# A change to a kernel

A Trainium2 kernel in raw Bass. Each change is traced through the code before it is run; then its result is given, and at the end why.

## The inputs

From the reference program:

~~~python
kernel_name = 'mk_decoder_preln_d1_seqx_r8_2adb53'
~~~

The reference program's inputs, by name, type and shape:

~~~text
x: float32 [32, 64, 512]
ctx_4096: float32 [32, 64, 512]
pos_BxS2: int32 [32, 64]
mask_BxSxS2_ik0: int32 [32, 64, 64]
L0_attn_in_proj_w: float32 [512, 2048]
L0_attn_conv_w: float32 [1024, 4]
L0_attn_conv_b: float32 [1024]
L0_attn_x_proj_w: float32 [64, 1024]
L0_attn_dt_proj_w: float32 [1024, 32]
L0_attn_dt_bias: float32 [1024]
L0_attn_A_log: float32 [1024, 16]
L0_attn_D_param: float32 [1024]
L0_attn_out_proj_w: float32 [512, 1024]
L0_attn_dt_ln_w: float32 [32]
L0_attn_B_ln_w: float32 [16]
L0_attn_C_ln_w: float32 [16]
L0_xattn_Wq: float32 [512, 4096]
L0_xattn_Wk: float32 [512, 1024]
L0_xattn_Wv: float32 [512, 1024]
L0_xattn_Wo: float32 [4096, 512]
L0_ffn_A_w: float32 [512, 512]
L0_ffn_B_w: float32 [512, 512]
L0_ffn_Wq_w: float32 [16, 512]
L0_ffn_keys: float32 [64, 16]
~~~

## The kernel

This version passes the check below. Parts that the changes do not touch are left out, as marked.

~~~python
from contextlib import ExitStack
import numpy as np
import concourse.bass as bass
from concourse import mybir
F32 = mybir.dt.float32
I32 = mybir.dt.int32
U32 = mybir.dt.uint32
BF16 = mybir.dt.bfloat16
F32R = mybir.dt.float32r
ALU = mybir.AluOpType
ACT = mybir.ActivationFunctionType
AX = mybir.AxisListType
P = 128
BATCH, SEQ, E = 32, 64, 512
NTOK = BATCH * SEQ
T = 512
NBLK = NTOK // T
TT = T // P
NB = T // SEQ
KE = E // P
DIN, NS, KC, R = 1024, 16, 4, 32
DT_TILES = DIN // P
SSM = R + 2 * NS
HEADS, KVH, D = 32, 8, 128
PAIRS = HEADS // 2
# ... lines 26 to 28 left out
LN_EPS, RMS_EPS = 1e-5, 1e-6
NCH = 4
# ... lines 31 to 37 left out
        self.sem = ctx.enter_context(nc.semaphore(name))
        self.per = per
    def upto(self, block, index):
        return block * self.per + (index + 1 + LEAD)
class Chain:
    def __init__(self, eng, stage, block):
        self.eng, self.stage, self.block, self.n = eng, stage, block, 0
# ... lines 45 to 47 left out
    def wait(self):
        self.eng.wait_ge(self.stage.sem, self.stage.upto(self.block, self.n - 1))
    def end(self):
        assert self.n == self.stage.per, (self.n, self.stage.per)
def build(nc, a, out):
    ctx = ExitStack()
    with ctx:
        start = {}
        def sb(name, shape, dt=F32):
            start[name] = -(-nc.sbuf_base // 32) * 32
            return ctx.enter_context(nc.sbuf_tensor(name, shape, dt))
# ... lines 59 to 69 left out
        xc = sb("xc", [P, DT_TILES, T])
# ... lines 71 to 75 left out
        hs = sb("hs", [P, NCH, CW])
# ... lines 77 to 86 left out
        pz = sb("pz", [P, TT, 2, P])
        oT = sb("oT", [P, 2, T])
        cosT = sb("cosT", [P, T])
        sinT = sb("sinT", [P, T])
# ... lines 91 to 105 stand in the diff
        posi = sb("posi", [P, TT], I32)
        posf = sb("posf", [P, 2, TT])
        posu = sb("posu", [P, TT], U32)
        stats = sb("stats", [P, TT, 6])
        mv = sb("mv", [P, TT, 2])
# ... lines 111 to 117 stand in the diff
        negm = sb("negm", [P, TT])
        gs = sb("gs", [P, TT])
        xn = dt[:, 0:TT, :]
        h2 = hs[:, :, :].rearrange("p c w -> p (c w)").rearrange("p (t e) -> p t e", e=E)
# ... lines 122 to 134 left out
        ctxT2 = over("ctxT_hi", [P, KE, T], "xm", 0), over("ctxT_lo", [P, KE, T], "xc", 0)
# ... lines 136 to 139 left out
        wo2 = [(over(f"wo_hi{p}", [P, CW], "bc", p * CW), over(f"wo_lo{p}", [P, CW], "xc", (KE + 2 * p) * T))
               for p in range(2)]
        acc = pb("acc", [P, TT, 512])
# ... lines 143 to 150 left out
        def stage(name, per):
            return Stage(nc, ctx, name, per)
        s_const = sem("const_loaded")
# ... lines 154 to 171 left out
        ln1 = stage("ln1_variance", 1)
        ln1r = stage("ln1_rstd", 1)
        ln1n = stage("ln1_done", TT)
        ln1t = stage("ln1_transposed", KE)
        xnr = stage("xnT_ready", KE)
        inx = stage("in_proj_x", DT_TILES)
        cv0 = stage("conv_tap_last", DT_TILES)
        cv = stage("conv_done", DT_TILES)
# ... lines 180 to 189 stand in the diff
        spe = stage("softplus_exp", NCH)
        spl = stage("softplus_ln", NCH)
        spd = stage("softplus_done", NCH)
        ur = stage("u_ready", NCH)
# ... lines 194 to 200 stand in the diff
        hcd = stage("state_times_c", NS * NCH)
        yad = stage("y_added", NS * NCH)
        pid = stage("pos_index_ready", 1)
        rot = stage("rotary_transposed", 1)
        rop = stage("rotary_ready", 1)
        ac0 = stage("acc_cleared", 1)
        qd = stage("q_done", PAIRS)
        kd = stage("k_done", KVH)
        vd = stage("v_done", KVH)
        qrd = stage("q_swapped", PAIRS)
        krd = stage("k_swapped", KVH)
        qt1 = stage("q_times_cos", PAIRS)
        qt2 = stage("q_times_sin", PAIRS)
        kt1 = stage("k_times_cos", KVH)
        kt2 = stage("k_times_sin", KVH)
        qrdy = stage("q_ready", PAIRS)
        krdy = stage("k_ready", KVH)
        vrdy = stage("v_ready", KVH)
        sd = stage("scores_done", PAIRS)
        srd = stage("scores_read", PAIRS)
        scf = stage("scores_prefilled", PAIRS)
        smx = stage("scores_max", PAIRS)
        exd = stage("exp_done", PAIRS)
        rcp = stage("sum_inverted", PAIRS)
        prdy = stage("probs_ready", PAIRS)
        ptd = stage("probs_transposed", PAIRS)
        ptr = stage("probsT_ready", PAIRS)
        pvd = stage("pv_done", PAIRS)
        ordy = stage("o_ready", PAIRS)
        wod = stage("wo_done", PAIRS)
        s_acth = sem("activations_hi")
        s_actl = sem("activations_lo")
        wqh = stage("wq_hi", PAIRS)
        wqs = stage("wq_split", PAIRS)
        woh = stage("wo_hi", PAIRS)
        wos = stage("wo_split", PAIRS)
        wkh = stage("wk_hi", KVH)
        wks = stage("wk_split", KVH)
# ... lines 239 to 241 left out
        ln3r = stage("ln3_rstd", 1)
        ln3n = stage("ln3_done", TT)
        ln3t = stage("ln3_transposed", KE)
        x3r = stage("x3T_ready", KE)
        rqd = stage("router_q", 1)
        rqr = stage("router_q_ready", 1)
        rsd = stage("router_scores", 1)
        rmd = stage("router_max", 1)
        rex = stage("router_exp", 1)
        awd = stage("a_proj", TT)
        zgd = stage("z_gated", TT)
        zgt = stage("z_transposed", KE)
# ... lines 254 to 264 left out
        ln2r = stage("ln2_rstd", 1)
# ... lines 266 to 293 left out
        def hold(eng):
            eng.sem_inc(s_hold, 1)
        def lead(eng, *stages):
            for s in stages:
                eng.sem_inc(s.sem if isinstance(s, Stage) else s, LEAD)
# ... lines 299 to 304 left out
        def steps(eng, one):
            with eng.Fori(0, NS // 2 - 1) as jj:
                one(jj, 0, False)
                one(jj, 1, False)
            one(NS // 2 - 1, 0, True)
# ... lines 310 to 316 stand in the diff
                eng.dma_start(wa[:, at % 2, :], src).then_inc(s_wa[at % 2], 16)
            def load_wa_j(i, at, jj, p, src):
                eng.wait_ge(wad, wa_base(i) + jj * 2 + (at + p + LEAD - 1))
                eng.dma_start(wa[:, p, :], src).then_inc(s_wa[p], 16)
            def load_wb(i, at, src):
                eng.wait_ge(wbd, wb_base(i) + at + (LEAD - 1))
                eng.dma_start(wb[:, at % 2, :], src).then_inc(s_wb[at % 2], 16)
# ... lines 324 to 326 left out
            lead(eng, s_out)
            eng.dma_start(xm[:, :, :], a["x"][0]).then_inc(s_x, 16)
            for n in range(W_DT):
# ... lines 330 to 332 left out
                if n == 0:
                    for dst, src in consts:
                        eng.dma_start(dst[...], src).then_inc(s_const, 16)
            def one(i, mamba, attn, nxt):
# ... lines 337 to 343 left out
                if mamba:
                    eng.wait_ge(sstr.sem, sstr.upto(i, 0))
                    eng.dma_start(scr[i].rearrange("c n t -> (c n) t"), ssmT[R:SSM, :]).then_inc(s_bcw, 16)
                    eng.wait_ge(s_bcw, i * 16 + 16)
                    for n in range(2):
                        eng.wait_ge(hcd.sem, hcd.upto(i, -1))
# ... lines 350 to 364 left out
                if nxt:
                    eng.wait_ge(ln1n.sem, ln1n.upto(i, TT - 1))
# ... lines 367 to 371 left out
                def step(jj, p, tail):
                    if attn:
                        if not tail:
                            load_wa_j(i, z_uses + 2, jj, p, a["wq"][jj * 2 + (2 + p)])
                            if p == 0:
                                eng.wait_ge(kd.sem, kd.upto(blk, jj))
                                eng.dma_start(wk[:, :, :], a["wk"][jj + 1]).then_inc(s_wk, 16)
                            else:
                                eng.wait_ge(vd.sem, vd.upto(blk, jj))
# ... lines 381 to 383 left out
                    if mamba and not tail:
                        eng.wait_ge(hcd.sem, hcd.upto(i, NCH * (p + 1) - 1) + jj * (2 * NCH))
# ... lines 386 to 388 left out
                if mamba:
                    eng.wait_ge(pid.sem, pid.upto(i, -1))
# ... lines 391 to 397 left out
                if mamba:
                    eng.wait_ge(kd.sem, kd.upto(i, -1))
                    hold(eng)
                    eng.wait_ge(vd.sem, vd.upto(i, -1))
                    hold(eng)
# ... lines 403 to 406 left out
                    hold(eng)
# ... lines 408 to 419 left out
                if attn:
                    eng.wait_ge(outr.sem, outr.upto(blk, 0))
                    eng.dma_start(out[blk], xn).then_inc(s_out, 16)
            iterations(eng, one)
# ... lines 424 to 430 stand in the diff
            G.affine_select(out=ident[:, :], in_=ident[:, :], compare_op=ALU.not_equal, fill=1.0, base=0,
                            pattern=[[-1, P]], channel_multiplier=1).then_inc(s_ident, 1)
            G.memset(mhalf[:, :], -0.5).then_inc(s_init, 1)
            G.memset(dA[:, :, :], 0.0).then_inc(s_init, 1)
            G.memset(pz[:, :, :, :], 0.0).then_inc(s_init, 1)
            G.memset(zeros[:, :].bitcast(F32), 0.0).then_inc(s_init, 1)
            eng.wait_ge(s_init, 4)
            def rstd(blk, variance, done, n):
                eng.wait_ge(variance.sem, variance.upto(blk, 0))
# ... lines 440 to 447 stand in the diff
                    G.tensor_tensor(two[1], raw, two[0].bitcast(F32), ALU.subtract).then_inc(both.sem, 1)
                def split_wq(jj, o):
                    p = o % 2
                    eng.wait_ge(s_wa[p], (wa_half(i) + (o // 2 + 1) + jj) * 16)
                    eng.wait_ge(qd.sem, qd.upto(i - 1, o - 2) + jj * 2)
                    hold(eng)
                    split(wa[:, p, :], [x[:, :] for x in wq2[p]], wqh, wqs, lambda s: s.upto(0, o) + jj * 2)
                    eng.wait_ge(wqs.sem, wqs.upto(0, o) + jj * 2)
                    eng.sem_inc(wad, 1)
                def split_wo(jj, o):
                    p = o % 2
                    eng.wait_ge(s_wb[p], (wb_half(i) + (o // 2 + 1) + jj) * 16)
                    eng.wait_ge(wod.sem, wod.upto(i - 1, o - 2) + jj * 2)
                    hold(eng)
                    split(wb[:, p, :], [x[:, :] for x in wo2[p]], woh, wos, lambda s: s.upto(0, o) + jj * 2)
                    eng.wait_ge(wos.sem, wos.upto(0, o) + jj * 2)
                    eng.sem_inc(wbd, 1)
                def split_wk(g):
                    eng.wait_ge(s_wk, (i - 1) * (16 * KVH) + g * 16 + 16)
                    eng.wait_ge(kd.sem, kd.upto(i - 1, -1) + g)
                    hold(eng)
                    split(wk[:, :, :], [x[:, :, :] for x in wk2], wkh, wks, lambda s: s.upto(0, 0) + g)
# ... lines 470 to 476 left out
                def step(jj, p, tail):
                    for c in range(NCH):
                        if c == 0:
                            eng.wait_ge(s_bc[p], i * (8 * NS) + jj * 16 + 16)
                        if p == 0:
                            eng.wait_ge(ur.sem, ur.upto(i, c))
                        eng.wait_ge(yad.sem, yad.upto(i, NCH * (p - 1) + c) + jj * (2 * NCH))
                        G.tensor_tensor(
                            hs[:, c, :].rearrange("p (d t) -> p d t", t=T), u[:, 2 * c:2 * c + 2, :],
                            bc[:, p, 0:1, :].to_broadcast([P, 2, T]), ALU.mult).then_inc(inr.sem, 1)
                if mamba:
                    steps(eng, step)
                else:
                    eng.wait_ge(yad.sem, yad.upto(i - 1, NS * NCH - 1))
# ... lines 491 to 496 left out
                if attn:
                    rstd(i - 1, ln3, ln3r, TT)
                if nxt:
                    rstd(i + 1, ln1, ln1r, TT)
                if mamba:
                    if attn:
                        eng.wait_ge(wod.sem, wod.upto(i - 1, PAIRS - 1))
                    eng.wait_ge(pid.sem, pid.upto(i, 0))
                    hold(eng)
                    for t in range(TT):
                        eng.indirect_dma_start(
                            out=tab[:, t, :], out_offset=None, in_=a["rotary"],
                            in_offset=bass.IndirectOffsetOnAxis(ap=posu[:, t:t + 1], axis=0)).then_inc(s_tab, 16)
                    rstd(i, ln2, ln2r, TT)
# ... lines 511 to 520 stand in the diff
                    eng.wait_ge(done.sem, done.upto(b, k))
                    S.activation(to[:, k, :], banks(k), ACT.Copy).then_inc(ready.sem, 1)
            def convolve(b):
                for s in range(DT_TILES + 1):
                    if s < DT_TILES:
                        eng.wait_ge(inx.sem, inx.upto(b, s))
                        S.activation(xc[:, s, :], acc[:, s % 4, :], ACT.Identity, bias=chan[:, 0, s:s + 1],
                                     scale=cw[:, s, KC - 1:KC]).then_inc(cv0.sem, 1)
                    if s >= 1:
                        eng.wait_ge(cv.sem, cv.upto(b, s - 1))
                        S.activation(xc[:, s - 1, :], xc[:, s - 1, :], ACT.Silu).then_inc(xcr.sem, 1)
            evacuate(xnT, bank, ln1t, xnr, 0)
            convolve(0)
            def one(i, mamba, attn, nxt):
                blk = i - 1
                def swap_q(jj, o):
                    eng.wait_ge(qd.sem, qd.upto(blk, o) + jj * 2)
                    eng.wait_ge(qrdy.sem, qrdy.upto(blk, o - 1) + jj * 2)
                    S.activation(qr[0:64, :, :], pq[64:128, :, :], ACT.Copy)
                    S.activation(qr[64:128, :, :], pq[0:64, :, :], ACT.Copy).then_inc(qrd.sem, 1)
                def swap_k(g):
                    eng.wait_ge(kd.sem, kd.upto(blk, 0) + g)
                    eng.wait_ge(krdy.sem, krdy.upto(blk, -1) + g)
                    S.activation(kr[0:64, :], pk[64:128, 0, :], ACT.Copy, scale=float(D) ** -0.5)
                    S.activation(kr[64:128, :], pk[0:64, 0, :], ACT.Copy,
                                 scale=float(D) ** -0.5).then_inc(krd.sem, 1)
                def evac_v(g):
                    eng.wait_ge(vd.sem, vd.upto(blk, 0) + g)
                    eng.wait_ge(pvd.sem, pvd.upto(blk, -1) + g * 2)
                    S.activation(vt[:, :, :], pk[:, 1, :].rearrange("p (t d) -> p t d", d=D),
                                 ACT.Copy).then_inc(vrdy.sem, 1)
                def prefill(jj, o):
                    eng.wait_ge(exd.sem, exd.upto(blk, o - 1) + jj * 2)
                    S.activation(sc[:, :, :], zeros[:, :].rearrange("p (b k) -> p b k", k=SEQ), ACT.Copy,
                                 bias=MASKED).then_inc(scf.sem, 1)
                def exps(jj, o):
# ... lines 557 to 560 left out
                    ins.then_inc(exd.sem, 1)
                def evac_pt(jj, p):
                    eng.wait_ge(ptd.sem, ptd.upto(blk, p) + jj * 2)
                    eng.wait_ge(pvd.sem, pvd.upto(blk, p - 1) + jj * 2)
# ... lines 565 to 568 left out
                    ins.then_inc(ptr.sem, 1)
                def evac_o(jj, p):
                    eng.wait_ge(pvd.sem, pvd.upto(blk, p) + jj * 2)
                    eng.wait_ge(wod.sem, wod.upto(blk, p - 1) + jj * 2)
# ... lines 573 to 577 left out
                    ins.then_inc(ordy.sem, 1)
                def decay(jj, p, c):
                    eng.wait_ge(scd.sem, scd.upto(i, NCH * p + c - 2) + jj * (2 * NCH))
# ... lines 581 to 586 left out
                    ins.then_inc(dar.sem, 1)
# ... lines 588 to 609 left out
                if not mamba:
                    eng.wait_ge(s_ctx, blk * 16 + 16)
                    S.activation(ctxT2[0][:, :, :], ctxT[:, :, :], ACT.Copy).then_inc(s_acth, 1)
                    eng.wait_ge(yr.sem, yr.upto(blk, DT_TILES - 1))
                    eng.wait_ge(qTr.sem, qTr.upto(blk, KE - 1))
                    S.activation(qT2[0][:, :, :], qT[:, :, :], ACT.Copy).then_inc(s_acth, 1)
                if attn:
# ... lines 617 to 624 stand in the diff
                    S.activation(sinT[:, :], pq[:, 1, :], ACT.Copy).then_inc(rop.sem, 1)
# ... lines 626 to 634 stand in the diff
                        if s == 0 and attn and (not isinstance(i, int) or i > 1):
                            eng.wait_ge(s_out, blk * 16 + LEAD)
                        S.activation(dt[:, s, :], acc[:, s % 4, :], ACT.Relu,
                                     bias=chan[:, 1, s:s + 1]).then_inc(dtv.sem, 1)
# ... lines 639 to 642 left out
                if mamba:
                    eng.wait_ge(dtv.sem, dtv.upto(i, DT_TILES - 1))
                    for c in range(NCH):
                        S.activation(u[:, 2 * c:2 * c + 2, :], u[:, 2 * c:2 * c + 2, :], ACT.Exp,
                                     scale=-1.0).then_inc(spe.sem, 1)
                    for c in range(NCH):
                        eng.wait_ge(spe.sem, spe.upto(i, c))
                        S.activation(hs[:, c, :], u[:, 2 * c:2 * c + 2, :].rearrange("p d t -> p (d t)"),
                                     ACT.Ln, bias=1.0).then_inc(spl.sem, 1)
                    eng.wait_ge(yr.sem, yr.upto(i, -1))
                    for s in range(4):
                        eng.wait_ge(inz.sem, inz.upto(i, s))
                        S.activation(silu_z(s), acc[:, s % 4, :], ACT.Silu).then_inc(szr.sem, 1)
                    for c in range(NCH):
                        eng.wait_ge(ur.sem, ur.upto(i, c))
# ... lines 658 to 661 left out
                        ins.then_inc(y0r.sem, 1)
                    eng.wait_ge(inz.sem, inz.upto(i, DT_TILES - 1))
                    for s in range(4, DT_TILES):
                        S.activation(silu_z(s), acc[:, s % 4, :], ACT.Silu).then_inc(szr.sem, 1)
                steps(eng, step)
                if attn:
                    evacuate(x3T, lambda k: acc[:, k, :], ln3t, x3r, blk)
                if nxt:
                    eng.wait_ge(yr.sem, yr.upto(i, DT_TILES - 1))
                    evacuate(xnT, bank, ln1t, xnr, i + 1)
                if attn:
                    eng.wait_ge(rqd.sem, rqd.upto(blk, 0))
                    S.activation(rq, pq[0:RD, 0, :], ACT.Copy).then_inc(rqr.sem, 1)
                    eng.wait_ge(rmd.sem, rmd.upto(blk, 0))
                    for t in range(TT):
                        ins = S.activation(gex[:, t, :], pq[:, 1, t * EXPERTS:(t + 1) * EXPERTS], ACT.Exp,
# ... lines 678 to 681 left out
                if attn:
                    evacuate(zgT, bank, zgt, zgr, blk)
                if mamba:
                    evacuate(qT, lambda k: acc[:, k, :], ln2t, qTr, i)
# ... lines 686 to 692 stand in the diff
            eng.wait_ge(s_init, 4)
            eng.wait_ge(s_aneg, 1)
            V.tensor_scalar(aneg[:, :, :], aneg[:, :, :], -1.0, None, ALU.mult).then_inc(s_aneg, 1)
            def norm(ch, x, to, b, variance, rstd, done):
                for t in range(TT):
                    ch(V.bn_stats(stats[:, t, :], x[:, t, :]))
                for t in range(TT):
                    ch.wait()
                    hold(eng)
                    ch(V.bn_aggr(mv[:, t, :], stats[:, t, :]))
                ch.wait()
                V.tensor_scalar(ve[:, 0:TT], mv[:, :, 1], LN_EPS, None, ALU.add).then_inc(variance.sem, 1)
                eng.wait_ge(rstd.sem, rstd.upto(b, 0))
                for t in range(TT):
                    V.tensor_scalar(to[:, t, :], x[:, t, :], mv[:, t, 0:1], rs[:, t:t + 1], ALU.subtract,
                                    ALU.mult).then_inc(done.sem, 1)
            def norm_in(b):
                ch = Chain(eng, ch_n, b)
                eng.wait_ge(s_x, b * 16 + 16)
                eng.wait_ge(ln1t.sem, ln1t.upto(b, -1))
                norm(ch, xm, xn1, b, ln1, ln1r, ln1n)
                ch.end()
            def convolve(b):
                ch = Chain(eng, ch_c, b)
                for s in range(DT_TILES):
                    eng.wait_ge(cv0.sem, cv0.upto(b, s))
                    x3 = acc[:, s % 4, :].rearrange("p (b t) -> p b t", t=SEQ)
                    y3 = xc[:, s, :].rearrange("p (b t) -> p b t", t=SEQ)
                    for d in range(1, KC):
                        ins = V.scalar_tensor_tensor(
                            out=y3[:, :, d:SEQ], in0=x3[:, :, 0:SEQ - d], scalar=cw[:, s, KC - 1 - d:KC - d],
                            in1=y3[:, :, d:SEQ], op0=ALU.mult, op1=ALU.add)
                        if d < KC - 1:
                            ch(ins)
# ... lines 727 to 755 stand in the diff
                    e, l, v = u[:, two, :], hs[:, c, :].rearrange("p (d t) -> p d t", t=T), oT[:, :, :]
                    eng.wait_ge(spe.sem, spe.upto(i, c))
                    ch(V.tensor_scalar(v, e, 1.0, 1.0, ALU.add, ALU.subtract))
                    eng.wait_ge(spl.sem, spl.upto(i, c))
                    ch(V.scalar_tensor_tensor(out=l, in0=e, scalar=2.0 ** -24, in1=l, op0=ALU.is_gt,
                                              op1=ALU.mult))
                    ch.wait()
                    ch(V.tensor_tensor(e, e, v, ALU.subtract))
                    ch.wait()
                    ch(V.tensor_tensor(l, l, e, ALU.add))
                    ch.wait()
                    V.tensor_tensor(dt[:, two, :], dt[:, two, :], l, ALU.add).then_inc(spd.sem, 1)
                    eng.wait_ge(spd.sem, spd.upto(i, c))
                    V.tensor_tensor(u[:, two, :], dt[:, two, :], xc[:, two, :], ALU.mult).then_inc(ur.sem, 1)
            def scan(i, jj, p, c):
                at = jj * (2 * NCH)
                eng.wait_ge(inr.sem, inr.upto(i, NCH * p + c) + at)
                eng.wait_ge(dar.sem, dar.upto(i, NCH * p + c) + at)
                V.tensor_tensor_scan(out=hs[:, c, :], data0=dA[:, c % 2, :], data1=hs[:, c, :], initial=0.0,
                                     op0=ALU.mult, op1=ALU.add).then_inc(scd.sem, 1)
            def times_c(i, jj, p, c):
                eng.wait_ge(scd.sem, scd.upto(i, NCH * p + c) + jj * (2 * NCH))
                h3 = hs[:, c, :].rearrange("p (d t) -> p d t", t=T)
                V.tensor_tensor(h3, h3, bc[:, p, 1:2, :].to_broadcast([P, 2, T]), ALU.mult).then_inc(hcd.sem, 1)
            def add_y(i, jj, p, c):
                eng.wait_ge(hcd.sem, hcd.upto(i, NCH * p + c) + jj * (2 * NCH))
                V.tensor_tensor(xc[:, 2 * c:2 * c + 2, :], xc[:, 2 * c:2 * c + 2, :],
                                hs[:, c, :].rearrange("p (d t) -> p d t", t=T), ALU.add).then_inc(yad.sem, 1)
            def attention_of(blk):
                def rope(x_ps, scale, swapped, to, cos, sin, t1, t2, ready, at):
                    if scale is None:
                        V.tensor_tensor(to, x_ps, cos, ALU.mult).then_inc(t1.sem, 1)
                    else:
                        V.scalar_tensor_tensor(out=to, in0=x_ps, scalar=scale, in1=cos, op0=ALU.mult,
                                               op1=ALU.mult).then_inc(t1.sem, 1)
                    V.tensor_tensor(swapped, swapped, sin, ALU.mult).then_inc(t2.sem, 1)
                    eng.wait_ge(t1.sem, at(t1))
                    eng.wait_ge(t2.sem, at(t2))
                    V.tensor_tensor(to, to, swapped, ALU.add).then_inc(ready.sem, 1)
                def rope_q(jj, o):
                    eng.wait_ge(qrd.sem, qrd.upto(blk, o) + jj * 2)
                    eng.wait_ge(sd.sem, sd.upto(blk, o - 1) + jj * 2)
# ... lines 798 to 804 left out
                def rope_k(g):
                    eng.wait_ge(krd.sem, krd.upto(blk, 0) + g)
                    eng.wait_ge(sd.sem, sd.upto(blk, -1) + g * 2)
                    rope(pk[:, 0, :], float(D) ** -0.5, kr[:, :], kT[:, :], cosT[:, :], sinT[:, :], kt1, kt2, krdy,
                         lambda s: s.upto(blk, 0) + g)
                def mask_scores(jj, o):
                    eng.wait_ge(sd.sem, sd.upto(blk, o) + jj * 2)
                    eng.wait_ge(scf.sem, scf.upto(blk, o) + jj * 2)
# ... lines 813 to 815 left out
                def max_scores(jj, o):
                    eng.wait_ge(srd.sem, srd.upto(blk, o) + jj * 2)
                    V.tensor_reduce(mx[:, :], sc[:, :, :], AX.X, ALU.max, negate=True).then_inc(smx.sem, 1)
                def invert_sum(jj, o):
                    eng.wait_ge(exd.sem, exd.upto(blk, o) + jj * 2)
                    V.reciprocal(sm[:, :], sm[:, :]).then_inc(rcp.sem, 1)
                def probs(jj, o):
                    eng.wait_ge(rcp.sem, rcp.upto(blk, o) + jj * 2)
                    V.tensor_tensor(pr[:, :, :], pr[:, :, :], sm[:, :].unsqueeze(2).to_broadcast([P, NB, SEQ]),
                                    ALU.mult).then_inc(prdy.sem, 1)
# ... lines 826 to 828 left out
            def one(i, mamba, attn, nxt):
                blk = i - 1
                rope_q, rope_k, mask_scores, max_scores, invert_sum, probs = attention_of(blk)
                if not mamba:
                    eng.wait_ge(opd.sem, opd.upto(blk, TT - 1))
                    for n, (x, two) in enumerate([(ctxT, ctxT2), (qT, qT2)]):
                        eng.wait_ge(s_acth, n + 1)
                        V.tensor_tensor(two[1][:, :, :], x[:, :, :], two[0][:, :, :].bitcast(F32),
# ... lines 837 to 843 stand in the diff
                    rope_k(0)
                    rope_q(0, 0)
                    for part in (mask_scores, max_scores, invert_sum, probs):
                        part(0, 0)
                    rope_q(0, 1)
                if mamba:
                    softplus(i, ch)
                    ch.end()
                    eng.wait_ge(y0r.sem, y0r.upto(i, NCH - 1))
                    hold(eng)
                def o_low(jj, p):
                    eng.wait_ge(ordy.sem, ordy.upto(blk, p) + jj * 2)
# ... lines 856 to 897 left out
                if mamba:
                    eng.wait_ge(yad.sem, yad.upto(i, NS * NCH - 1))
                    eng.wait_ge(szr.sem, szr.upto(i, DT_TILES - 1))
                    if not attn:
                        for s in range(DT_TILES):
                            V.tensor_tensor(xc[:, s, :], xc[:, s, :], y_bank(s), ALU.add).then_inc(s_ysum, 1)
                    for s in range(DT_TILES):
                        if not attn:
                            eng.wait_ge(s_ysum, s + 1)
                        V.tensor_tensor(xc[:, s, :], xc[:, s, :], silu_z(s), ALU.mult).then_inc(yr.sem, 1)
                if mamba:
# ... lines 909 to 911 left out
                    cp.wait()
                    cp(V.tensor_tensor(posf[:, 1, :], posi[:, :], posf[:, 0, :], ALU.add))
                    cp.wait()
                    V.tensor_scalar(posu[:, :], posf[:, 1, :], 0.0, float(MAXPOS - 1), ALU.max,
                                    ALU.min).then_inc(pid.sem, 1)
                    cp.end()
                if attn:
                    ca = Chain(eng, ch_a, blk)
                    eng.wait_ge(wod.sem, wod.upto(blk, PAIRS - 1))
                    eng.wait_ge(s_xa, blk * 16 + 16)
                    for t in range(TT):
                        V.tensor_tensor(xa[:, t, :], xa[:, t, :], acc[:, t, :], ALU.add).then_inc(x2r.sem, 1)
# ... lines 924 to 927 left out
                if mamba:
                    cm = Chain(eng, ch_m, i)
                    eng.wait_ge(s_xr, i * 16 + 16)
                    for t in range(TT):
                        eng.wait_ge(opd.sem, opd.upto(i, t))
                        V.tensor_tensor(xr[:, t, :], xr[:, t, :], bank(t), ALU.add).then_inc(x1r.sem, 1)
# ... lines 934 to 936 left out
                if attn:
                    eng.wait_ge(rsd.sem, rsd.upto(blk, 0))
                    hold(eng)
                    for t in range(TT):
                        raw = pq[:, 1, t * EXPERTS:(t + 1) * EXPERTS]
                        ca(V.max(top[:, t, 0:8], raw))
                        ca.wait()
                        hold(eng)
                        ca(V.match_replace(rsc[:, t, :], top[:, t, 0:8], raw, NEG))
                        ca.wait()
                        hold(eng)
                        ca(V.max(top[:, t, 8:16], rsc[:, t, :]))
                        ca.wait()
                        hold(eng)
                        ca(V.match_replace(rsc[:, t, :], top[:, t, 8:16], rsc[:, t, :], NEG))
                    ca.wait()
                    V.tensor_scalar(negm[:, :], top[:, :, 0], -1.0, None, ALU.mult).then_inc(rmd.sem, 1)
# ... lines 954 to 957 left out
                    ca.wait()
                    ca(V.tensor_reduce(gs[:, :], gate, AX.X, ALU.add))
                    ca.wait()
                    ca(V.reciprocal(gs[:, :], gs[:, :]))
                    ca.wait()
                    for t in range(TT):
                        ca(V.tensor_scalar(gate[:, t, :], gate[:, t, :], gs[:, t:t + 1], SCALING, ALU.mult,
                                           ALU.mult))
                    ca.wait()
                if nxt:
                    convolve(i + 1)
                if attn:
                    for t in range(TT):
                        eng.wait_ge(awd.sem, awd.upto(blk, t))
                        V.tensor_tensor(zg[:, t, :].rearrange("p (e r) -> p e r", r=RANK),
                                        (bank(t) if nxt else acc[:, t, :]).rearrange("p (e r) -> p e r", r=RANK),
                                        gate[:, t, :].unsqueeze(2).to_broadcast([P, EXPERTS, RANK]),
                                        ALU.mult).then_inc(zgd.sem, 1)
                if attn:
                    for t in range(TT):
                        eng.wait_ge(bwd.sem, bwd.upto(blk, t))
                        ins = V.tensor_tensor(xn[:, t, :], xa[:, t, :], bank(t), ALU.add)
                    ins.then_inc(outr.sem, 1)
                    ca.end()
# ... lines 982 to 993 stand in the diff
                for k in range(KE):
                    for t in range(TT):
                        if k == 0:
                            eng.wait_ge(normed.sem, normed.upto(b, t))
                        ins = M.transpose(banks(k)[:, t * P:(t + 1) * P], x[:, t, k * P:(k + 1) * P], ident[:, :])
# ... lines 999 to 1001 left out
            def project_in(b, loaded, banks, free, done):
                for s in range(DT_TILES):
# ... lines 1004 to 1006 left out
                    for k in range(KE):
                        ins = M.matmul(banks(s % 4), wa4((s // 2) % 2)[:, k, (s % 2) * P:(s % 2 + 1) * P],
# ... lines 1009 to 1013 left out
            def free_conv(b):
                def free(s):
                    if s >= 4:
                        eng.wait_ge(cv.sem, cv.upto(b, s - 4))
                return free
            turn(xn1, bank, ln1n, ln1t, 0)
            eng.wait_ge(xnr.sem, xnr.upto(0, KE - 1))
            project_in(0, lambda n: eng.wait_ge(s_wa[n % 2], 16 * (n // 2 + 1)), accs, free_conv(0), inx)
            def one(i, mamba, attn, nxt):
# ... lines 1023 to 1025 left out
                def use_wa(at):
                    eng.wait_ge(s_wa[at % 2], (wa_half(i) + (at // 2 + 1)) * 16)
                def use_wb(at):
                    eng.wait_ge(s_wb[at % 2], (wb_half(i) + (at // 2 + 1)) * 16)
# ... lines 1030 to 1032 left out
                def project_q(jj, o):
                    p = o % 2
                    if not mamba:
                        eng.wait_ge(wqs.sem, wqs.upto(0, o) + jj * 2)
# ... lines 1037 to 1042 left out
                        ins.then_inc(qd.sem, 1)
# ... lines 1044 to 1050 left out
                    ins.then_inc(qd.sem, 1)
                def free_wa(jj, o):
                    if not mamba:
                        return
                    eng.wait_ge(qd.sem, qd.upto(blk, o) + jj * 2)
                    eng.sem_inc(wad, 1)
                def project_k(g):
                    if not mamba:
                        eng.wait_ge(wks.sem, wks.upto(0, 0) + g)
# ... lines 1060 to 1063 left out
                        ins.then_inc(kd.sem, 1)
# ... lines 1065 to 1069 left out
                    ins.then_inc(kd.sem, 1)
                def project_v(g):
# ... lines 1072 to 1076 left out
                    ins.then_inc(vd.sem, 1)
                def scores(jj, o):
                    eng.wait_ge(qrdy.sem, qrdy.upto(blk, o) + jj * 2)
# ... lines 1080 to 1083 left out
                    ins.then_inc(sd.sem, 1)
                def turn_probs(jj, p, last):
# ... lines 1086 to 1091 left out
                    ins.then_inc(ptd.sem, 1)
                def values(jj, p):
                    eng.wait_ge(ptr.sem, ptr.upto(blk, p) + jj * 2)
                    eng.wait_ge(vrdy.sem, vrdy.upto(blk, 0) + jj)
# ... lines 1096 to 1098 left out
                    ins.then_inc(pvd.sem, 1)
                def project_o(jj, o, half, stop):
                    if not mamba:
                        if half == 0:
                            eng.wait_ge(olo.sem, olo.upto(0, o) + jj * 2)
                            eng.wait_ge(wos.sem, wos.upto(0, o) + jj * 2)
# ... lines 1105 to 1110 left out
                        if half == 1:
                            ins.then_inc(wod.sem, 1)
                        return
                    if half == 0:
                        eng.wait_ge(ordy.sem, ordy.upto(blk, o) + jj * 2)
# ... lines 1116 to 1120 left out
                    if half == 1:
                        ins.then_inc(wod.sem, 1)
                def free_wb(jj, o):
                    if not mamba:
                        return
                    eng.wait_ge(wod.sem, wod.upto(blk, o) + jj * 2)
# ... lines 1127 to 1151 left out
                    if last:
                        project_o(jj, p, 0, True)
                        project_o(jj, p, 1, True)
                        free_wb(jj, p)
# ... lines 1156 to 1165 stand in the diff
                    eng.wait_ge(s_tab, blk * (16 * TT) + 16 * TT)
                    hold(eng)
                    for c in range(2):
                        for t in range(TT):
# ... lines 1170 to 1175 stand in the diff
                    project_k(0)
                    project_v(0)
                    eng.wait_ge(rop.sem, rop.upto(blk, 0))
                    eng.wait_ge(qTr.sem, qTr.upto(blk, KE - 1))
# ... lines 1180 to 1190 stand in the diff
                            eng.wait_ge(dtv.sem, dtv.upto(i, s - 4))
                        M.matmul(acc[:, s % 4, :], dtw[:, s * P:(s + 1) * P], ssmT[0:R, :], start=True,
                                 stop=True).then_inc(dtd.sem, 1)
                if attn:
# ... lines 1195 to 1198 left out
                if mamba:
                    eng.wait_ge(dtv.sem, dtv.upto(i, DT_TILES - 1))
# ... lines 1201 to 1204 left out
                if not attn:
                    eng.wait_ge(szr.sem, szr.upto(i, DT_TILES - 1))
                    for s in range(DT_TILES):
                        M.matmul(y_bank(s), zeros[:, 0:P], zeros[:, :], start=True, stop=False)
                    def sum_y(jj, p, tail):
                        for c in range(NCH):
                            eng.wait_ge(hcd.sem, hcd.upto(i, NCH * p + c) + jj * (2 * NCH))
                            for d in range(2):
                                ins = M.matmul(y_bank(2 * c + d), ident[:, :], hs[:, c, d * T:(d + 1) * T],
                                               start=False, stop=(tail and p == 1))
                            ins.then_inc(yad.sem, 1)
# ... lines 1216 to 1229 left out
                if mamba:
                    if attn:
                        eng.wait_ge(ordy.sem, ordy.upto(blk, PAIRS - 1))
# ... lines 1233 to 1247 left out
                if nxt:
                    turn(xn1, bank, ln1n, ln1t, i + 1)
                    eng.wait_ge(xnr.sem, xnr.upto(i + 1, KE - 1))
                if attn:
# ... lines 1252 to 1255 left out
                    ins.then_inc(rqd.sem, 1)
# ... lines 1257 to 1260 left out
                    ins.then_inc(rsd.sem, 1)
# ... lines 1262 to 1265 left out
                if attn:
                    if nxt:
                        eng.wait_ge(rex.sem, rex.upto(blk, 0))
                    for k in range(KE):
                        if k % 2 == 0:
                            use_wa(at_a + k // 2)
                        for t in range(TT):
                            ins = M.matmul(bank(t) if nxt else acc[:, t, :], x3T[:, k, t * P:(t + 1) * P],
                                           wb2_of_wa(k // 2)[:, k % 2, :], start=(k == 0), stop=(k == KE - 1))
                            if k == KE - 1:
                                ins.then_inc(awd.sem, 1)
                        if k % 2 == 1:
                            eng.drain().then_inc(wad, 1)
                    turn(zg, bank, zgd, zgt, blk)
                    eng.wait_ge(zgr.sem, zgr.upto(blk, KE - 1))
                    for k in range(KE):
                        if k % 2 == 0:
                            use_wb(at_b + k // 2)
                        for t in range(TT):
                            ins = M.matmul(bank(t), zgT[:, k, t * P:(t + 1) * P], wb2(k // 2)[:, k % 2, :],
# ... lines 1286 to 1290 left out
                if mamba:
                    if nxt:
                        eng.wait_ge(cv.sem, cv.upto(i + 1, DT_TILES - 1))
# ... lines 1294 to 1297 left out
_KC = np.ascontiguousarray
def _tables():
    inv = (np.float32(1.0) / np.float32(THETA) ** (np.arange(0, D, 2, dtype=np.float32) / np.float32(D))).astype(
        np.float32)
# ... lines 1302 to 1307 stand in the diff
    w = {k: np.asarray(v) for k, v in inputs.items()}
    def cols(m, width):
        return _KC(m.reshape(KE, P, -1, width).transpose(2, 1, 0, 3))
    def rows2(m):
        return _KC(m.reshape(-1, 2, P, E).transpose(0, 2, 1, 3))
    inw = w["L0_attn_in_proj_w"]
    arrays = {
        "x": _KC(w["x"].reshape(NBLK, TT, P, E).transpose(0, 2, 1, 3)),
        "ctx": _KC(w["ctx_4096"].reshape(NBLK, T, KE, P).transpose(0, 3, 2, 1)),
        "pos": _KC(w["pos_BxS2"].reshape(NBLK, TT, P).transpose(0, 2, 1)),
        "mask": _KC(w["mask_BxSxS2_ik0"].reshape(NBLK, NB, SEQ, SEQ).transpose(0, 2, 1, 3)),
        "wx": cols(inw[:, :DIN], 2 * P), "wz": cols(inw[:, DIN:], 2 * P),
        "wq": cols(w["L0_xattn_Wq"], 2 * P), "wk": cols(w["L0_xattn_Wk"], D), "wv": cols(w["L0_xattn_Wv"], D),
        "wo": rows2(w["L0_xattn_Wo"]), "ow": rows2(w["L0_attn_out_proj_w"].T),
        "aw": rows2(w["L0_ffn_A_w"].T), "bw": rows2(w["L0_ffn_B_w"].T),
        "xpw": _KC(w["L0_attn_x_proj_w"].T.reshape(DT_TILES, P, SSM).transpose(1, 0, 2)),
# ... lines 1324 to 1331 stand in the diff
        "alog": _KC(w["L0_attn_A_log"].reshape(DT_TILES, P, NS).transpose(1, 0, 2)),
        "rotary": _tables(),
    }
    nc = _bacc.Bacc("TRN2", target_bir_lowering=False, num_devices=1)
# ... lines 1336 to 1344 left out
~~~

## The check

Each version is built for the chip and then run in the instruction-level simulator with its race detector on. The run must end, and the outputs must be finite and agree with the reference within bounds. A version can fail by a data race, a semaphore race, a deadlock, NaN or inf, wrong values, a read of memory that it has not written, or a refusal by the build. The simulator fills memory that was never written with NaN and refuses most reads of bytes that still belong to an earlier tile.

## Change 1, to the kernel above

~~~diff
--- before.py
+++ after.py
@@ -91,15 +91,16 @@
         mask = sb("mask", [P, NB, SEQ], I32)
         sc = sb("sc", [P, NB, SEQ])
         ssmT = sb("ssmT", [SSM, T])
-        ssq = sb("ssq", [P, TT, SSM])
-        ssn = sb("ssn", [P, TT, SSM])
+        ssq = sb("ssq", [SSM, T])
+        rms = sb("rms", [SSM, T])
+        grp = sb("grp", [SSM, SSM])
         ident = sb("ident", [P, P])
         zeros = sb("zeros", [P, 512], BF16)
         xpw = sb("xpw", [P, DT_TILES, SSM])
         dtw = sb("dtw", [R, DIN])
         rqw = sb("rqw", [P, KE, RD])
         rkw = sb("rkw", [RD, EXPERTS])
-        lnw = sb("lnw", [P, SSM])
+        lnw = sb("lnw", [SSM, 1])
         cw = sb("cw", [P, DT_TILES, KC])
         chan = sb("chan", [P, 3, DT_TILES])
         aneg = sb("aneg", [P, DT_TILES, NS])
@@ -111,7 +112,6 @@
         ve = sb("ve", [P, 16])
         rs = sb("rs", [P, 16])
         mhalf = sb("mhalf", [P, 16])
-        ss = sb("ss", [P, TT, 3])
         mx = sb("mx", [P, NB])
         sm = sb("sm", [P, NB])
         top = sb("top", [P, TT, 16])
@@ -180,10 +180,10 @@
         xcr = stage("xc_ready", DT_TILES)
         ssd = stage("ssm_done", 1)
         ssqd = stage("ssm_squared", 1)
-        ssv = stage("ssm_mean_square", 1)
+        ssg = stage("ssm_mean_square", 1)
+        ssv = stage("ssm_mean_square_and_eps", 1)
         ssr = stage("ssm_rms", 1)
-        ssnd = stage("ssm_normalised", 1)
-        sst = stage("ssm_transposed", 1)
+        ssi = stage("ssm_rms_inverted", 1)
         sstr = stage("ssmT_ready", 1)
         dtd = stage("dt_proj", DT_TILES)
         dtv = stage("dt_read", DT_TILES)
@@ -194,7 +194,7 @@
         y0r = stage("y_started", NCH)
         ch_n = stage("dve_ln1", 2 * TT)
         ch_c = stage("dve_conv", (KC - 2) * DT_TILES)
-        ch_f = stage("dve_ssm_softplus", 6 + 4 * NCH)
+        ch_f = stage("dve_softplus", 4 * NCH)
         dar = stage("decay_ready", NS * NCH)
         inr = stage("scan_input_ready", NS * NCH)
         scd = stage("scan_done", NS * NCH)
@@ -310,7 +310,7 @@
             one(NS // 2 - 1, 1, True)
         @block.sync
         def _(eng):
-            consts = [(xpw, a["xpw"]), (dtw, a["dtw"]), (rqw, a["rqw"]), (rkw, a["rkw"]), (lnw, a["lnw"]),
+            consts = [(xpw, a["xpw"]), (dtw, a["dtw"]), (rqw, a["rqw"]), (rkw, a["rkw"]), (lnw, a["lnw"]), (grp, a["grp"]),
                       (cw, a["cw"]), (chan, a["chan"]), (aneg, a["alog"])]
             def load_wa(i, at, src):
                 eng.wait_ge(wad, wa_base(i) + at + (LEAD - 1))
@@ -424,7 +424,7 @@
             eng.wait_ge(s_out, 16 * NBLK + LEAD)
         @block.gpsimd
         def _(eng):
-            lead(eng, ln1r, ssr, ln2r, ln3r, inr, wqh, wqs, woh, wos, wkh, wks)
+            lead(eng, ln1r, ln2r, ln3r, inr, wqh, wqs, woh, wos, wkh, wks)
             G = nc.gpsimd
             G.memset(ident[:, :], 0.0).then_inc(s_ident, 1)
             eng.wait_ge(s_ident, 1)
@@ -440,8 +440,6 @@
                 G.tensor_tensor(rs[:, 0:n], ve[:, 0:n], mhalf[:, 0:n], ALU.pow).then_inc(done.sem, 1)
             rstd(0, ln1, ln1r, TT)
             def one(i, mamba, attn, nxt):
-                if mamba:
-                    rstd(i, ssv, ssr, 3 * TT)
                 def split(raw, two, hi, both, value):
                     G.tensor_scalar(two[0], raw, 1.0, None, ALU.mult).then_inc(hi.sem, 1)
                     eng.wait_ge(hi.sem, value(hi))
@@ -511,10 +509,10 @@
             iterations(eng, one)
         @block.scalar
         def _(eng):
-            lead(eng, xnr, cv0, xcr, ssqd, sstr, dtv, spe, spl, dar, rop, qrd, krd, vrdy, y0r, scf, exd, ptr, ordy,
+            lead(eng, xnr, cv0, xcr, ssqd, ssr, dtv, spe, spl, dar, rop, qrd, krd, vrdy, y0r, scf, exd, ptr, ordy,
                  x3r, rqr, rex, zgr, szr, qTr)
             S = nc.scalar
-            eng.wait_ge(s_const, 16 * 8)
+            eng.wait_ge(s_const, 16 * 9)
             S.activation(aneg[:, :, :], aneg[:, :, :], ACT.Exp).then_inc(s_aneg, 1)
             def evacuate(to, banks, done, ready, b):
                 for k in range(KE):
@@ -617,8 +615,9 @@
                     prefill(0, 0)
                 if mamba:
                     eng.wait_ge(ssd.sem, ssd.upto(i, 0))
-                    S.activation(ssq[:, :, :], acc[:, 0, 0:TT * SSM].rearrange("p (t c) -> p t c", c=SSM),
-                                 ACT.Square).then_inc(ssqd.sem, 1)
+                    S.activation(ssq[:, :], acc[0:SSM, 0, :], ACT.Square).then_inc(ssqd.sem, 1)
+                    eng.wait_ge(ssv.sem, ssv.upto(i, 0))
+                    S.activation(rms[:, :], rms[:, :], ACT.Sqrt).then_inc(ssr.sem, 1)
                 if attn:
                     eng.wait_ge(rot.sem, rot.upto(blk, 0))
                     S.activation(cosT[:, :], pq[:, 0, :], ACT.Copy)
@@ -626,9 +625,6 @@
                     swap_k(0)
                     evac_v(0)
                     swap_q(0, 0)
-                if mamba:
-                    eng.wait_ge(sst.sem, sst.upto(i, 0))
-                    S.activation(ssmT[:, :], acc[0:SSM, 1, :], ACT.Copy).then_inc(sstr.sem, 1)
                     for s in range(DT_TILES):
                         eng.wait_ge(dtd.sem, dtd.upto(i, s))
                         S.activation(u[:, s, :], acc[:, s % 4, :], ACT.Abs, bias=chan[:, 1, s:s + 1])
@@ -686,7 +682,7 @@
             iterations(eng, one)
         @block.vector
         def _(eng):
-            lead(eng, ln1, ln1n, cv, ssv, ssnd, spd, ur, ch_n, ch_c, ch_f, scd, hcd, yad, pid, qt1, qt2, kt1, kt2, qrdy,
+            lead(eng, ln1, ln1n, cv, ssv, ssi, sstr, spd, ur, ch_n, ch_c, ch_f, scd, hcd, yad, pid, qt1, qt2, kt1, kt2, qrdy,
                  krdy, srd, smx, rcp, prdy, x2r, ln3, ln3n, rmd, zgd, outr, ch_p, ch_a, yr, x1r,
                  ln2, ln2n, ch_m, olo)
             V = nc.vector
@@ -727,29 +723,14 @@
                             ch.wait()
                     ins.then_inc(cv.sem, 1)
                 ch.end()
-            def ssm_rows(i, ch):
-                eng.wait_ge(ssqd.sem, ssqd.upto(i, 0))
-                ch(V.tensor_reduce(ss[:, :, 0], ssq[:, :, 0:R], AX.X, ALU.add))
-                ch(V.tensor_reduce(ss[:, :, 1:3], ssq[:, :, R:SSM].rearrange("p t (c n) -> p t c n", n=NS), AX.X,
-                                   ALU.add))
-                ch.wait()
-                ve3 = ve[:, 0:3 * TT].rearrange("p (t c) -> p t c", c=3)
-                ch(V.tensor_scalar(ve3[:, :, 0], ss[:, :, 0], 1.0 / R, RMS_EPS, ALU.mult, ALU.add))
-                V.tensor_scalar(ve3[:, :, 1:3], ss[:, :, 1:3], 1.0 / NS, RMS_EPS, ALU.mult,
-                                ALU.add).then_inc(ssv.sem, 1)
-                ch.wait()
+            def ssm_rows(i):
+                eng.wait_ge(ssg.sem, ssg.upto(i, 0))
+                V.tensor_scalar(rms[:, :], acc[0:SSM, 1, :], RMS_EPS, None, ALU.add).then_inc(ssv.sem, 1)
                 eng.wait_ge(ssr.sem, ssr.upto(i, 0))
-                rs3 = rs[:, 0:3 * TT].rearrange("p (t c) -> p t c", c=3)
-                ps3 = acc[:, 0, 0:TT * SSM].rearrange("p (t c) -> p t c", c=SSM)
-                ch(V.tensor_tensor(ssn[:, :, 0:R], ps3[:, :, 0:R], rs3[:, :, 0:1].to_broadcast([P, TT, R]),
-                                   ALU.mult))
-                for c in range(2):
-                    at = R + c * NS
-                    ch(V.tensor_tensor(ssn[:, :, at:at + NS], ps3[:, :, at:at + NS],
-                                       rs3[:, :, 1 + c:2 + c].to_broadcast([P, TT, NS]), ALU.mult))
-                ch.wait()
-                V.tensor_tensor(ssn[:, :, :], ssn[:, :, :], lnw[:, :].unsqueeze(1).to_broadcast([P, TT, SSM]),
-                                ALU.mult).then_inc(ssnd.sem, 1)
+                V.reciprocal(rms[:, :], rms[:, :]).then_inc(ssi.sem, 1)
+                eng.wait_ge(ssi.sem, ssi.upto(i, 0))
+                V.scalar_tensor_tensor(out=ssmT[:, :], in0=acc[0:SSM, 0, :], scalar=lnw[:, 0:1], in1=rms[:, :],
+                                       op0=ALU.mult, op1=ALU.mult).then_inc(sstr.sem, 1)
             def softplus(i, ch):
                 for c in range(NCH):
                     two = slice(2 * c, 2 * c + 2)
@@ -837,7 +818,7 @@
                                         ALU.subtract).then_inc(s_actl, 1)
                 if mamba:
                     ch = Chain(eng, ch_f, i)
-                    ssm_rows(i, ch)
+                    ssm_rows(i)
                 if attn:
                     eng.wait_ge(s_mask, blk * 32 + 32)
                     eng.wait_ge(rop.sem, rop.upto(blk, 0))
@@ -982,12 +963,12 @@
             iterations(eng, one)
         @block.tensor
         def _(eng):
-            lead(eng, ln1t, inx, ssd, sst, dtd, rot, ac0, qd, kd, vd, sd, ptd, pvd, wod, ln3t, rqd, rsd, awd, zgt,
+            lead(eng, ln1t, inx, ssd, ssg, dtd, rot, ac0, qd, kd, vd, sd, ptd, pvd, wod, ln3t, rqd, rsd, awd, zgt,
                  bwd, inz, opd, ln2t, wad, wbd)
             M = nc.tensor
             eng.wait_ge(s_ident, 2)
             eng.wait_ge(s_init, 4)
-            eng.wait_ge(s_const, 16 * 8)
+            eng.wait_ge(s_const, 16 * 9)
             def accs(k):
                 return acc[:, k, :]
             def turn(x, banks, normed, done, b):
@@ -1156,10 +1137,9 @@
                 if mamba:
                     eng.wait_ge(qTr.sem, qTr.upto(i, -1))
                     eng.wait_ge(xcr.sem, xcr.upto(i, DT_TILES - 1))
-                    for t in range(TT):
-                        for s in range(DT_TILES):
-                            ins = M.matmul(acc[:, 0, t * SSM:(t + 1) * SSM], xc[:, s, t * P:(t + 1) * P],
-                                           xpw[:, s, :], start=(s == 0), stop=(s == DT_TILES - 1))
+                    for s in range(DT_TILES):
+                        ins = M.matmul(acc[0:SSM, 0, :], xpw[:, s, :], xc[:, s, :], start=(s == 0),
+                                       stop=(s == DT_TILES - 1))
                     ins.then_inc(ssd.sem, 1)
                 if attn:
                     eng.wait_ge(outr.sem, outr.upto(blk, -1))
@@ -1170,6 +1150,11 @@
                             ins = M.transpose(pq[:, c, t * P:(t + 1) * P], tab[:, t, c * D:(c + 1) * D],
                                               ident[:, :])
                     ins.then_inc(rot.sem, 1)
+                if mamba:
+                    eng.wait_ge(ssqd.sem, ssqd.upto(i, 0))
+                    hold(eng)
+                    M.matmul(acc[0:SSM, 1, :], grp[:, :], ssq[:, :], start=True, stop=True).then_inc(ssg.sem, 1)
+                if attn:
                     eng.wait_ge(s_ctx, blk * 16 + 16)
                     if not mamba:
                         eng.wait_ge(s_actl, 2)
@@ -1180,11 +1165,6 @@
                     project_q(0, 0)
                     free_wa(0, 0)
                 if mamba:
-                    eng.wait_ge(ssnd.sem, ssnd.upto(i, 0))
-                    hold(eng)
-                    for t in range(TT):
-                        ins = M.transpose(acc[0:SSM, 1, t * P:(t + 1) * P], ssn[:, t, :], ident[:, :])
-                    ins.then_inc(sst.sem, 1)
                     eng.wait_ge(sstr.sem, sstr.upto(i, 0))
                     for s in range(DT_TILES):
                         if s >= 4:
@@ -1302,6 +1282,11 @@
     f = np.arange(MAXPOS, dtype=np.float32)[:, None] * inv[None, :]
     c, s = np.cos(f), np.sin(f)
     return np.concatenate([c, c, -s, s], axis=1).astype(np.float32)
+def _groups():
+    g = np.zeros((SSM, SSM), np.float32)
+    for at, size in ((0, R), (R, NS), (R + NS, NS)):
+        g[at:at + size, at:at + size] = 1.0 / size
+    return g
 def kernel(**inputs):
     import concourse.bacc as _bacc
     from concourse.bass_utils import run_bass_kernel_spmd as _run
@@ -1324,8 +1309,8 @@
         "dtw": _KC(w["L0_attn_dt_proj_w"].T),
         "rqw": _KC(w["L0_ffn_Wq_w"].T.reshape(KE, P, RD).transpose(1, 0, 2)),
         "rkw": _KC(w["L0_ffn_keys"].T),
-        "lnw": _KC(np.broadcast_to(np.concatenate(
-            [w["L0_attn_dt_ln_w"], w["L0_attn_B_ln_w"], w["L0_attn_C_ln_w"]])[None, :], (P, SSM))),
+        "lnw": _KC(np.concatenate([w["L0_attn_dt_ln_w"], w["L0_attn_B_ln_w"], w["L0_attn_C_ln_w"]])[:, None]),
+        "grp": _groups(),
         "cw": _KC(w["L0_attn_conv_w"].reshape(DT_TILES, P, KC).transpose(1, 0, 2)),
         "chan": _KC(np.stack([w["L0_attn_conv_b"], w["L0_attn_dt_bias"], w["L0_attn_D_param"]]).reshape(
             3, DT_TILES, P).transpose(2, 0, 1)),
~~~

### Trace

1. Hunks, in order.
 - SBUF: `ssq` becomes [SSM, T]; `rms` [SSM, T] and `grp` [SSM, SSM] are new; `lnw` becomes [SSM, 1]; `ssn` and `ss` go.
 - Stages: `ssnd` and `sst` go; `ssg` and `ssi` are new; `ch_f` falls to 4 * NCH.
 - Sync: `consts` gains `grp`. GpSimd: `ssr` leaves its lead, and `rstd(i, ssv, ssr, 3 * TT)` goes.
 - Scalar: lead list, `16 * 9`, Square over `acc[0:SSM, 0, :]`, Sqrt on `rms`, and removal of three lines after `swap_q(0, 0)`.
 - Vector: lead list and a new `ssm_rows`. Tensor: `16 * 9`, a transposed projection into bank 0, a `grp` matmul into bank 1, and the removed transposes.
 - Host: `_groups`, `lnw` as a column, `grp`.

2. Space and shapes. SSM = 32 + 2*16 = 64. Per partition, `ssq` goes from 4*64*4 = 1024 B to 512*4 = 2048 B; `rms` adds 2048 B and `grp` 256 B. `ssn` frees 1024 B, `lnw` drops from 256 B to 4 B, and `ss` frees 48 B. Growth is about 2 KiB. The total stands in lines left out and cannot be formed.

3. Constants. The old list holds xpw, dtw, rqw, rkw, lnw, cw, chan, aneg: eight DMAs. With `grp` there are nine, each adding 16, so `16 * 9` = 144 means all landed. Both Scalar and Tensor wait for that, and `grp` arrives before its matmul. Vector reads `lnw` only after `ssg`, which follows a Tensor instruction behind the constant wait, so that read is covered.

4. Operands. `M.matmul(acc[0:SSM, 0, :], xpw[:, s, :], xc[:, s, :], ...)`: stationary [128, 64], moving [128, 512], output 64 by 512 fp32, exactly one 2 KiB bank. The `grp` matmul has K = 64, M = 64, N = 512, also one bank. In `ssm_rows`, `scalar_tensor_tensor` has in0 in PSUM and in1 `rms` in SBUF; the Trainium skill's PSUM page allows a VectorE instruction one tensor input from PSUM, and pointer scalars do not count. All operands start at partition 0. These are legal.

5. New chain, iteration 0. Tensor raises `ssd` after eight matmuls. Scalar waits `ssd`, squares bank 0 into `ssq`, raises `ssqd`. Tensor waits `ssqd`, writes bank 1, raises `ssg`. Vector waits `ssg`, writes `rms` plus eps, raises `ssv`. Scalar waits `ssv`, takes Sqrt in place, raises `ssr`. Vector waits `ssr`, inverts, waits its own `ssi`, writes `ssmT`, raises `sstr`. Is bank 0 touched by two engines at once? Scalar's Square precedes `ssqd`, and Vector's read comes after `ssr`; Tensor's next bank 0 write follows `eng.wait_ge(sstr.sem, sstr.upto(i, 0))`. Ordered. Conv readers of bank 1 are finished, because Tensor waited `xcr.upto(i, DT_TILES - 1)` and each `xcr` follows its `cv`.

6. Leads and chain counts. `ssr` is now raised by Scalar and led by Scalar; `ssv`, `ssi` and `sstr` are led by Vector, their raiser; `ssg` by Tensor. `softplus` calls `ch` for v, for the gated l, for e minus v, and for l plus e: 4 per c, so 4 * NCH = 16 matches `ch.end()`. No mismatch.

7. The removed Scalar lines. Before, the block read `if mamba:` at the outer level, then the `sst` wait, the `ssmT` copy, and the loop `for s in range(DT_TILES):` one level in. The hunk header `-626,9 +625,6` counts three removed lines: `if mamba:` itself is one of them. What guards the loop now? The preceding lines `swap_k(0)`, `evac_v(0)`, `swap_q(0, 0)` stand at the same indentation as the `for`, under the `if attn:` that opens with `eng.wait_ge(rot.sem, rot.upto(blk, 0))`. So the loop is the tail of `if attn:`. The indentation is consistent, so Python accepts it without complaint.

8. Which iterations have mamba without attn? `blk = i - 1`, so at i = 0 there is no block to attend to. The code has a branch for it: `if not attn:` in Vector adds `y_bank(s)` and in Tensor defines `sum_y`, both within mamba work. The lines of `iterations` are left out, but such a pass exists in those branches, as does the `not mamba` pass at the end.

9. Run i = 0, mamba True, attn False. Scalar passes Square and Sqrt, then skips the `if attn:` body together with the loop. No Abs into `u`, no Relu into `dt`, and no `then_inc(dtv.sem, 1)` is issued. The next printed Scalar block is `if mamba:` with `eng.wait_ge(dtv.sem, dtv.upto(i, DT_TILES - 1))`. `upto(0, 7)` is 8 + LEAD, while the semaphore holds only LEAD from `lead(eng, ...)`. Scalar is the engine that raises `dtv`, and its raising instructions are not in the stream for this pass. Could another engine raise it? `dtv` occurs in `then_inc` only in this loop, and is led only by Scalar. Nothing can raise it.

10. Other engines in that pass. Tensor issues dt matmuls for s = 0 to 3, then at s = 4 waits `dtv.upto(i, 0)` = 1 + LEAD, which also never comes. Vector's `softplus` waits `spe`, which Scalar raises after its stuck wait. Sync and GpSimd wait behind `hcd`, `ur` and the like. All engines stop.

11. The opposite case, for completeness: the last pass with attn and no mamba would run the loop and wait `dtd.upto(i, s)`, though Tensor issues dt matmuls only under `if mamba:`. It would also block, but the run does not get that far.

12. Is anything met earlier? Up to the stuck wait, no stale read, bank overlap or NaN source was found in steps 3 to 5: `rms` is written before Sqrt, and eps keeps the reciprocal finite. The dt loop being swallowed by `if attn:` is certain on every schedule in the first pass. Forecast: Scalar waits for ever on `dtv`, so the run ends in a deadlock. The rest of the redesign looks sound.

Verdict before the run: it deadlocks (chance of passing: 3 in 100).

### Result

The version deadlocked.

~~~text
DeadlockException: Deadlock detected!
simulate(): machine quiescent with 42 timeline(s) still parked — deadlock:
  core 0 I-100: parked on SemWait { wait: SyncWait { sync_type: semaphore, id: 220, ant_name: Some("wa_used"), wait_mode: sem_ge_imm, wait_value: Some(13), wait_reg: None }, receive_overhead_ns: 0 }
  core 0 I-1238: parked on SemWait { wait: SyncWait { sync_type: semaphore, id: 139, ant_name: Some("dt_read"), wait_mode: sem_ge_imm, wait_value: Some(16), wait_reg: None }, receive_overhead_ns: 8 }
  core 0 I-2791: parked on SemWait { wait: SyncWait { sync_type: semaphore, id: 140, ant_name: Some("softplus_exp"), wait_mode: sem_ge_imm, wait_value: Some(9), wait_reg: None }, receive_overhead_ns: 7 }
[cut]
~~~

## Trying a fix

Steps 7 and 9 found this. `dt_read` at 16 fits Scalar's `dtv.upto(0, 7)`, which is 8 + `LEAD`, if `LEAD` is 8; `softplus_exp` at 9 is then Vector's `spe.upto(0, 0)`. The loop needs its own `if mamba:`, which also cures step 11.

~~~diff
--- before.py
+++ after.py
@@ -626,4 +626,5 @@
                     evac_v(0)
                     swap_q(0, 0)
+                if mamba:
                     for s in range(DT_TILES):
                         eng.wait_ge(dtd.sem, dtd.upto(i, s))
~~~

The loop again runs in every pass with `mamba` and in no other, so `dtv` reaches its count in pass 0 and the last pass does not wait on `dtd`. The middle passes are untested: there Scalar waits for `ssv` before it evacuates the rotary banks, while Tensor issues the `grp` matmul after those transposes. The printed waits form no cycle. Left-out lines and the numeric bounds remain the risk. Chance of passing: 88 in 100.

The patched version passed the check.

The check passes, in the passes with `mamba` alone, with both conditions and with `attn` alone, so the patch cures the fault and adds no wait. It gives up no part of the change and needs no second place mended. The middle passes, left open by the forecast, ended without a deadlock. The passing run does not show the value of `LEAD`; 8 is inferred from the wait values of the failed run. The check is a simulator run, not a run on a chip.

## Why change 1 failed

The deciding rule comes from the code: a wait for at least a count ends only if the increments issued, from the lead, earlier passes and this one, can reach that count. Here `dtv.upto(0, 7)` counts eight increments of pass 0 above the lead, and none of them was issued. Before the change, the `if mamba:` above the `sst` wait and the `ssmT` copy protected the loop as well. A chip would hang too, since the Trainium skill's page on debugging hangs lists an unsatisfiable semaphore wait as a cause of a hang.

The trace in hindsight. Steps 7 and 9 decided it, and they hold. Step 10 is off in one detail: "Sync and GpSimd wait behind `hcd`, `ur` and the like". The message shows a wait on `wa_used` for 13, and in the printed code only `load_wa` and `load_wa_j`, both Sync's, wait on `wad`. So Sync likely stopped there. Step 8 rested on the left-out lines of `iterations`; the wait values 16 and 9, which both fit block 0 with `LEAD` = 8, bear it out. Step 2 left the space total open; the patched version, with the same buffers, shows that they fit. Step 11's second block, on `dtd` in the last pass, was not run; there `dtd.upto(4, 0)` is 41 against 40. The patched version does not have it.

To carry over. When an edit removes statements from the head of a guarded block, check that the guard line survives and which `if` now owns the remaining lines; then run the passes where the two conditions differ, looking for waits whose increments were skipped.
